# A change to a kernel

A Trainium2 kernel in Tile for eight cores. Each change is traced through the code before it is run; then its result is given, and at the end why.

## The inputs

From the reference program:

~~~python
kernel_name = 'mk_adj_resnorm_d2_adj_r2_a782b7'
_drawn_inputs = setup_float32
def setup_float32(seed: int=0):
    np.random.seed(seed)
    _w = jnp.asarray
    def _rec_inputs():
        import jax
        import jax.numpy as jnp
        _gk = jax.random.key(0)
        x = -0.0002928 + 1 * jax.random.normal(jax.random.fold_in(_gk, 1), (2048, 512), jnp.float32)
        _a = jax.random.bernoulli(jax.random.fold_in(_gk, 2), 0.00390625, (2048, 2048))
        _af = _a.astype(jnp.float32)
        adj = _af
        return (x, adj)
    x, adj = _rec_inputs()
    def _L0_gnn_setup():
        import jax, jax.numpy as jnp
        import numpy as np
        N = 2048
        D_IN = 512
        H = 16
        DH = D_IN // H
        ALPHA = 0.2
        MASK_VAL = -65500.0
        key = jax.random.key(0)
        ks = jax.random.split(key, 7)
        x = jax.random.normal(ks[0], (N, D_IN), dtype=jnp.float32)
        adj = jax.random.randint(ks[1], (N, N), 0, 2).astype(jnp.float32)
        s = 1.0 / np.sqrt(D_IN)
        W_seq = jax.random.normal(ks[2], (D_IN, D_IN), dtype=jnp.float32) * s
        a1 = jax.random.normal(ks[3], (DH,), dtype=jnp.float32) / np.sqrt(DH)
        a2 = jax.random.normal(ks[4], (DH,), dtype=jnp.float32) / np.sqrt(DH)
        W_out = jax.random.normal(ks[5], (D_IN, D_IN), dtype=jnp.float32) * s
        b_out = jax.random.normal(ks[6], (D_IN,), dtype=jnp.float32) * 0.01
        return {'x': x, 'adj': adj, 'W_seq': W_seq, 'a1': a1, 'a2': a2, 'W_out': W_out, 'b_out': b_out}
    _L0_gnn_all = _L0_gnn_setup()
    _L0_gnn_in = {k: v for k, v in _L0_gnn_all.items() if k in ('W_seq', 'a1', 'a2', 'W_out', 'b_out')}
    del _L0_gnn_all
    def _L1_gnn_setup():
        import jax, jax.numpy as jnp
        import numpy as np
        N = 4096
        D = 512
        def adjacent_mat(adj):
            adj = adj + jnp.eye(adj.shape[0], dtype=adj.dtype)
            deg = jnp.sum(adj, axis=1)
            dinv = jnp.where(deg > 0, deg ** (-0.5), 0.0).astype(adj.dtype)
            return dinv[:, None] * adj * dinv[None, :]
        key = jax.random.key(0)
        k1, k2 = jax.random.split(key)
        x = jax.random.normal(k1, (N, D), dtype=jnp.float32)
        Coefficient2 = 1e-08 * jnp.ones((N, N), dtype=jnp.float32)
        A = jax.random.uniform(k2, (N, N), dtype=jnp.float32)
        return {'x': x, 'Coefficient2': Coefficient2, 'A': A}
    _L1_gnn_all = _L1_gnn_setup()
    _L1_gnn_in = {k: v for k, v in _L1_gnn_all.items() if k in ()}
    del _L1_gnn_all
    return {'x': x, 'adj': adj, 'L0_gnn_W_seq': _L0_gnn_in['W_seq'], 'L0_gnn_a1': _L0_gnn_in['a1'], 'L0_gnn_a2': _L0_gnn_in['a2'], 'L0_gnn_W_out': _L0_gnn_in['W_out'], 'L0_gnn_b_out': _L0_gnn_in['b_out']}
def setup_float32(seed=0):
    import zlib
    import numpy as np
    out = dict(_drawn_inputs(seed))
    spreads = {}
    factors = {}
    for name, (base, spread) in spreads.items():
        noise = np.random.default_rng([zlib.crc32(name.encode()), seed]).standard_normal(out[name].shape)
        drawn = base * np.exp(spread * noise) if base else spread * noise
        out[name] = jnp.asarray(drawn.astype(out[name].dtype))
    for name, factor in factors.items():
        out[name] = (out[name] * factor).astype(out[name].dtype)
    return out
def setup_inputs():
    return {k: jnp.asarray(v).astype(jnp.bfloat16) for k, v in setup_float32(0).items()}
~~~

## The kernel

This version passes the check below.

~~~python
from contextlib import ExitStack
from concourse import mybir
import concourse.bass as bass
from concourse.masks import make_identity
BF = mybir.dt.bfloat16
F32 = mybir.dt.float32
ALU = mybir.AluOpType
ACTF = mybir.ActivationFunctionType
AX = mybir.AxisListType
N, D, H, DH = 2048, 512, 16, 32
R = 256
JT = 16
HE = 9
HA = H - HE
NP = 4
HV = DH + 1
VW = H * HV
FW = VW + 2 * H
GROUPS = [list(range(8))]
LN_EPS = 1e-5
CLAMP = 24.5
ITILES = ((0, 96), (96, 96), (192, 64))
NC = 4
CW = D // NC
def input_shard_spec():
    return {}
def kernel(tc, ins, outs):
    nc = tc.nc
    x_in, adj = ins["x"], ins["adj"]
    w_in, a1_in, a2_in = ins["L0_gnn_W_seq"], ins["L0_gnn_a1"], ins["L0_gnn_a2"]
    wo_in, b_in = ins["L0_gnn_W_out"], ins["L0_gnn_b_out"]
    out = outs[0]
    with ExitStack() as ctx:
        cst = ctx.enter_context(tc.tile_pool(name="cst", bufs=1))
        wk = ctx.enter_context(tc.tile_pool(name="wk", bufs=2))
        ps = ctx.enter_context(tc.tile_pool(name="ps", bufs=5, space=bass.MemoryType.PSUM))
        ap_ = ctx.enter_context(tc.tile_pool(name="ap_", bufs=1, space=bass.MemoryType.PSUM))
        sh = ctx.enter_context(tc.tile_pool(name="sh", bufs=1))
        big = ctx.enter_context(tc.tile_pool(name="big", bufs=2))
        ctx.enter_context(tc.manual_schedule())
        V, A, G, P = nc.vector, nc.scalar, nc.gpsimd, nc.tensor
        def bank(shape, dt, name):
            return ps.tile(shape, dt, name=name, tag="bank")
        def held(i, shape, dt, name):
            return ap_.tile(shape, dt, name=name, tag=f"att{i}")
        x_sb = cst.tile([128, 2, D], BF, name="x_sb")
        w_sb = cst.tile([128, 4, D], BF, name="w_sb")
        wo_sb = cst.tile([128, 4, D], BF, name="wo_sb")
        ar = cst.tile([128, 3, N], BF, name="ar")
        ac = cst.tile([128, JT, R], BF, name="ac")
        a12 = cst.tile([128, 2, DH], BF, name="a12")
        b_bc = cst.tile([128, D], BF, name="b_bc")
        pid_a = A.partition_id()
        A.dma_start(a12[:, 0, :], a1_in[:].partition_broadcast(128))
        A.dma_start(a12[:, 1, :], a2_in[:].partition_broadcast(128))
        for i in range(2):
            nc.sync.dma_start(w_sb[:, 2 * i:2 * i + 2], w_in.rearrange("(k p) f -> p k f", p=128)[:, 2 * i:2 * i + 2])
        pid = nc.sync.partition_id()
        nc.sync.dma_start(x_sb[:], x_in[bass.ds(pid * R, R), :].rearrange("(t p) f -> p t f", p=128))
        for q, (lo, n) in enumerate(ITILES):
            nc.sync.dma_start(ar[0:n, q, :], adj[bass.ds(pid * R + lo, n), :])
        zero = cst.tile([128, 512], BF, name="zero")
        V.memset(zero[:], 0.0)
        warm = bank([128, 512], F32, "warm")
        def keep_warm(n):
            for _ in range(n):
                P.matmul(warm[:], zero[:, 0:128], zero[:], start=True, stop=True)
        keep_warm(8)
        tiny = cst.tile([128, 1], F32, name="tiny")
        A.activation(tiny[:], zero[:, 0:1], ACTF.Exp)
        ident = cst.tile([128, 128], BF, name="ident")
        make_identity(nc, ident[:])
        ident2 = cst.tile([128, 128], BF, name="ident2")
        ones = cst.tile([128, 128], BF, name="ones")
        V.memset(ones[:], 1.0)
        mhalf = cst.tile([128, 2], F32, name="mhalf")
        V.memset(mhalf[:], -0.5)
        wa = cst.tile([128, 4, 112], BF, name="wa")
        V.memset(wa[:], 0.0)
        mr = sh.tile([128, 3, N], BF, name="mr", tag="b")
        V.memset(mr[64:96, 2, :], 0.0)
        V.tensor_scalar(out=ident2[:], in0=ident[:], scalar1=2.0, scalar2=None, op0=ALU.mult)
        dg = cst.tile([128, 3, HE, 96], BF, name="dg")
        G.memset(dg[64:96, 2], 0.0)
        G.memset(dg[96:112], -1.0)
        G.affine_select(out=dg[96:112].rearrange("p q h i -> p q h i"), in_=dg[96:112], compare_op=ALU.is_equal, fill=0.0, base=0,
                        pattern=[[0, 3], [-1, HE], [0, 96]], channel_multiplier=1)
        dm = cst.tile([128, DH], BF, name="dm")
        bm = cst.tile([128, 4], BF, name="bm")
        with nc.allow_low_precision("sums of an identity"):
            V.tensor_reduce(out=dm[:], in_=ident[:].rearrange("p (g d) -> p d g", d=DH), axis=AX.X, op=ALU.add)
            V.tensor_reduce(out=bm[:], in_=ident[:].rearrange("p (g d) -> p g d", d=DH), axis=AX.X, op=ALU.add)
        ad = cst.tile([128, 2, DH], BF, name="ad")
        V.tensor_tensor(out=ad[:], in0=a12[:], in1=dm[:].unsqueeze(1).to_broadcast([128, 2, DH]), op=ALU.mult)
        acol = cst.tile([128, 2], F32, name="acol")
        V.tensor_reduce(out=acol[:], in_=ad[:], axis=AX.X, op=ALU.add)
        blk = cst.tile([128, 2, 4], BF, name="blk")
        V.tensor_tensor(out=blk[:], in0=acol[:].unsqueeze(2).to_broadcast([128, 2, 4]), in1=bm[:].unsqueeze(1).to_broadcast([128, 2, 4]), op=ALU.mult)
        wT = cst.tile([128, 4, D], BF, name="wT")
        pw = [bank([128, 2, D], BF, f"pw{i}") for i in range(2)]
        for k in range(4):
            for c in range(4):
                P.transpose(pw[c // 2][:, c % 2, k * 128:(k + 1) * 128], w_sb[:, k, c * 128:(c + 1) * 128], ident[:])
        A.copy(wT[:, 0:2], pw[0][:])
        V.tensor_copy(wT[:, 2:4], pw[1][:])
        xT = cst.tile([128, 4, R], BF, name="xT")
        px = bank([128, 2, 4, 128], BF, "px")
        for t in range(2):
            for k in range(4):
                P.transpose(px[:, t, k, :], x_sb[:, t, k * 128:(k + 1) * 128], ident[:])
        for t in range(2):
            V.tensor_copy(xT[:, :, t * 128:(t + 1) * 128], px[:, t])
        pwa = bank([128, 4, 4, 2, 4], F32, "pwa")
        for k in range(4):
            for c in range(4):
                P.matmul(pwa[:, k, c], wT[:, c, k * 128:(k + 1) * 128], blk[:], start=True, stop=True, skip_group_check=True)
        V.tensor_copy(wa[:, :, 96:112].rearrange("p k (c g) -> p k c g", g=4), pwa[:, :, :, 1, :])
        s1w = cst.tile([128, 4, H], BF, name="s1w")
        A.copy(s1w[:].rearrange("p k (c g) -> p k c g", g=4), pwa[:, :, :, 0, :])
        A.copy(wa[:, :, 0:HA], s1w[:, :, HE:H])
        A.copy(wa[:, :, HA:H], s1w[:, :, 0:HE])
        seq = [held(t, [128, D], F32, f"seq{t}") for t in range(2)]
        sc = held(2, [128, 2, H], F32, "sc")
        def project(t):
            for k in range(4):
                P.matmul(seq[t][:], xT[:, k, t * 128:(t + 1) * 128], w_sb[:, k, :], start=(k == 0), stop=(k == 3))
        project(0)
        for t in range(2):
            for k in range(4):
                P.matmul(sc[:, t, :], xT[:, k, t * 128:(t + 1) * 128], wa[:, k, 96:112], start=(k == 0), stop=(k == 3), skip_group_check=True)
        sT_ps = bank([112, R], F32, "sT_ps")
        for k in range(4):
            P.matmul(sT_ps[:], wa[:, k, :], xT[:, k, :], start=(k == 0), stop=(k == 3))
        pc = bank([128, 3, HE], F32, "pc")
        for q, (lo, n) in enumerate(ITILES):
            for k in range(4):
                P.matmul(pc[0:n, q, :], xT[:, k, lo:lo + n], wa[:, k, HA:H], start=(k == 0), stop=(k == 3), skip_group_check=True)
        project(1)
        rm = cst.tile([128, 3], F32, name="rm")
        V.memset(rm[:], 1.0)
        rd_ = cst.tile([128, 3, 96], BF, name="rd_")
        ec = cst.tile([128, 3, HE], F32, name="ec")
        eb = cst.tile([128, 3, HE], BF, name="eb")
        def row_max(q):
            n = ITILES[q][1]
            V.tensor_scalar(out=mr[0:n, q, :], in0=ar[0:n, q, :], scalar1=-3e38, scalar2=None, op0=ALU.max, op1=ALU.max, accum_out=rm[0:n, q:q + 1])
        def row_mask(q):
            n = ITILES[q][1]
            V.tensor_scalar(out=mr[0:n, q, :], in0=ar[0:n, q, :], scalar1=rm[0:n, q:q + 1], scalar2=None, op0=ALU.is_equal)
        arT = cst.tile([128, JT, R], BF, name="arT")
        mT = cst.tile([128, JT, R], BF, name="mT")
        rmb = cst.tile([128, R], BF, name="rmb")
        ebc = cst.tile([128, HA, R], BF, name="ebc")
        def transpose_group(j4):
            pm = bank([128, 4, R], BF, "pm")
            for q, (lo, n) in enumerate(ITILES):
                for g in range(4):
                    jb = j4 * 4 + g
                    P.transpose(pm[:, g, lo:lo + n], ar[0:n, q, jb * 128:(jb + 1) * 128], ident[0:n, 0:n])
            A.copy(arT[:, j4 * 4:j4 * 4 + 4, :], pm[:])
        def mask_group(j4):
            V.tensor_tensor(out=mT[:, j4 * 4:j4 * 4 + 4, :], in0=arT[:, j4 * 4:j4 * 4 + 4, :], in1=rmb[:].unsqueeze(1).to_broadcast([128, 4, R]), op=ALU.is_equal)
        row_max(0)
        rT = cst.tile([128, R], BF, name="rT")
        s1c = cst.tile([HA, R], F32, name="s1c")
        eT = cst.tile([HA, R], BF, name="eT")
        mine_f = cst.tile([128, 2, FW // 2], F32, name="mine_f")
        every_f = sh.tile([128, 2, 8, FW // 2], F32, name="every_f", tag="a")
        mine = mine_f[:].bitcast(BF)
        every = every_f[:].bitcast(BF)
        mv = mine[:, :, 0:VW].rearrange("p t (h c) -> p t h c", c=HV)
        e1 = cst.tile([128, 2, H], F32, name="e1")
        rb = cst.tile([128, 2, H], BF, name="rb")
        mine2 = cst.tile([128, 2, HE, HV], BF, name="mine2")
        every2 = cst.tile([128, 2, 8, HE, HV], BF, name="every2")
        with tc.collective(replica_groups=GROUPS, shared_outs=[mr[96:112, q] for q in range(3)] + [t_[:, t] for t_ in (every_f, every2) for t in range(2)], sems=5) as cc:
            A.activation(e1[:], sc[:], ACTF.Exp)
            A.activation(rT[96:112], sT_ps[96:112], ACTF.Exp, scale=-0.8)
            rinc = 0
            for q in range(3):
                rinc += cc.remote_dma_broadcast_einops(mr[96:112, q].rearrange("p (r i) -> p r i", r=8), rT[96:112], remote_sem=cc.sems[2], repeat="R p f -> S p R f")
            cc.wait_inc(cc.sems[2], rinc, acquire=[mr[96:112, q] for q in range(3)])
            A.activation(rb[:], sc[:], ACTF.Exp, scale=-0.8)
            A.copy(mine_f[:, :, VW // 2:], rb[:])
            A.copy(mv[:, :, :, DH:HV], e1[:].unsqueeze(3))
            V.tensor_scalar(out=s1c[:], in0=sT_ps[0:HA], scalar1=0.8, scalar2=CLAMP, op0=ALU.mult, op1=ALU.min)
            for q, (lo, n) in enumerate(ITILES):
                V.tensor_scalar(out=ec[0:n, q], in0=pc[0:n, q, :], scalar1=0.8, scalar2=CLAMP, op0=ALU.mult, op1=ALU.min)
            for q, (lo, n) in enumerate(ITILES):
                A.activation(eb[0:n, q], ec[0:n, q], ACTF.Exp)
            A.activation(eT[:], s1c[:], ACTF.Exp)
            for t in range(2):
                V.tensor_tensor(out=mv[:, t, :, 0:DH], in0=seq[t][:].rearrange("p (h d) -> p h d", d=DH),
                                in1=e1[:, t].unsqueeze(2).to_broadcast([128, H, DH]), op=ALU.mult)
                inc = cc.remote_dma_broadcast_einops(every_f[:, t], mine_f[:, t], remote_sem=cc.sems[t], repeat="R p f -> S p R f")
                cc.wait_inc(cc.sems[t], inc, acquire=[every_f[:, t]])
                if t == 0:
                    row_max(1)
            for q, (lo, n) in enumerate(ITILES):
                G.affine_select(out=dg[0:n, q, :, 0:n], in_=eb[0:n, q].unsqueeze(2).to_broadcast([n, HE, n]), compare_op=ALU.is_equal,
                                fill=0.0, base=0, pattern=[[0, HE], [-1, n]], channel_multiplier=1)
            for t in range(2):
                G.tensor_tensor(out=mine2[:, t], in0=mv[:, t, 0:HE, :], in1=rb[:, t, 0:HE].unsqueeze(2).to_broadcast([128, HE, HV]), op=ALU.mult)
                inc = cc.remote_dma_broadcast_einops(every2[:, t], mine2[:, t], remote_sem=cc.sems[3 + t], repeat="R p h c -> S p R h c")
                cc.wait_inc(cc.sems[3 + t], inc, acquire=[every2[:, t]])
        row_max(2)
        row_mask(0)
        row_mask(1)
        row_mask(2)
        att = [held(i, [128, 512], F32, f"att{i}") for i in range(3)]
        transpose_group(0)
        for h in range(0, HA, 2):
            w = min(2, HA - h)
            pe = bank([128, 2, R], F32, "pe")
            for g in range(w):
                P.matmul(pe[:, g, :], ident[0:HA, h + g:h + g + 1].to_broadcast([HA, 128]), eT[:], start=True, stop=True)
            A.copy(ebc[:, h:h + w, :], pe[:, 0:w, :])
        for q, (lo, n) in enumerate(ITILES):
            A.activation(rd_[0:n, q, 0:n], ident[0:n, 0:n], ACTF.Copy, scale=rm[0:n, q:q + 1])
        for i in range(3):
            P.matmul(att[i][:], ident[:], zero[:], start=True, stop=False, skip_group_check=True)
        def spread_max():
            prm = bank([128, R], F32, "prm")
            for q, (lo, n) in enumerate(ITILES):
                P.matmul(prm[:, lo:lo + n], ones[0:n, :], rd_[0:n, q, 0:n], start=True, stop=True, skip_group_check=True)
            V.tensor_copy(rmb[:], prm[:])
            mask_group(0)
        def acc(t, h):
            return att[t][:, h * HV:(h + 1) * HV] if h < 15 else att[2][:, t * HV:(t + 1) * HV]
        pp = [None] * JT
        def where(s):
            t_, r_ = s // 8, s % 8
            return t_, r_, 2 * r_ + t_
        def masks(s, q):
            lo, n = ITILES[q]
            jb = where(s)[2]
            cuts = (0, 5, HE) if n == 96 else (0, 8, HE)
            for h0, h1 in zip(cuts, cuts[1:]):
                pm = bank([128, 512], F32, "pmask")
                P.matmul(pm[:, 0:(h1 - h0) * n], mr[0:112, q, jb * 128:(jb + 1) * 128], dg[0:112, q, h0:h1, 0:n], start=True, stop=True)
                A.activation(pp[s][:, h0:h1, lo:lo + n], pm[:, 0:(h1 - h0) * n].rearrange("p (h i) -> p h i", i=n), ACTF.Relu)
        def others(s):
            t_, r_, jb = where(s)
            v = every[:, t_, r_, :]
            u = big.tile([128, HA, R], BF, name="u")
            cut = H - (2 if s == 0 else NP)
            for h in list(range(cut, H)) + list(range(HE, cut)):
                V.tensor_scalar(out=u[:, h - HE, :], in0=ebc[:, h - HE, :], scalar1=every_f[:, t_, r_, VW // 2 + h:VW // 2 + h + 1], scalar2=None, op0=ALU.max)
            for lo, hi, eng in ((cut, H, G), (HE, cut, V)):
                eng.tensor_tensor(out=pp[s][:, lo:hi, :], in0=u[:, lo - HE:hi - HE, :],
                                  in1=mT[:, jb, :].unsqueeze(1).to_broadcast([128, hi - lo, R]), op=ALU.mult)
        def av(s, t, heads):
            t_, r_, jb = where(s)
            for h in heads:
                P.matmul(acc(t, h), pp[s][:, h, t * 128:(t + 1) * 128], every[:, t_, r_, h * HV:(h + 1) * HV], start=False, stop=(s == JT - 1), skip_group_check=True)
        def av2(s, t):
            P.matmul(att[t][:, 0:HE * HV], mT[:, where(s)[2], t * 128:(t + 1) * 128], every2[:, s // 8, s % 8].rearrange("p h c -> p (h c)"), start=False, stop=False, skip_group_check=True)
        sT = ac
        def sym(j0, j1, eng):
            eng.tensor_tensor(out=sT[:, j0:j1], in0=arT[:, j0:j1], in1=ac[:, j0:j1], op=ALU.add)
        pp[0] = big.tile([128, H, R], BF, name="p")
        masks(0, 0)
        masks(0, 1)
        spread_max()
        masks(0, 2)
        others(0)
        transpose_group(1)
        pp[1] = big.tile([128, H, R], BF, name="p")
        masks(1, 0)
        masks(1, 1)
        for s in range(JT):
            if 0 < s < JT - 1:
                pp[s + 1] = big.tile([128, H, R], BF, name="p")
                masks(s + 1, 0)
            for t in range(2):
                av(s, t, range(HE, H))
            if 0 < s < JT - 1:
                masks(s + 1, 1)
            late = [s - 2] if s < JT - 1 else [s - 2, s - 1, s]
            for t in range(2):
                if t == 1 and s + 1 < JT:
                    masks(s + 1, 2)
                for sl in late:
                    if sl >= 0:
                        av2(sl, t)
                av(s, t, range(HE))
            if s in (0, 1):
                transpose_group(2 + s)
            if s + 1 < JT:
                others(s + 1)
            if s == 2:
                A.dma_start(ac[:], adj[:, bass.ds(pid_a * R, R)].rearrange("(k p) i -> p k i", p=128))
                A.dma_start(wo_sb[:], wo_in.rearrange("(k p) f -> p k f", p=128))
                A.dma_start(b_bc[:], b_in[:].partition_broadcast(128))
            if s in (0, 2, 4):
                mask_group(1 + s // 2)
            if s in (6, 8, 10, 12):
                sym(2 * s - 12, 2 * s - 8, V)
        dgr = bank([128, 2], F32, "dgr")
        for t in range(2):
            for jb in range(JT):
                P.matmul(dgr[:, t:t + 1], sT[:, jb, t * 128:(t + 1) * 128], ones[:, 0:1], start=(jb == 0), stop=(jb == JT - 1), skip_group_check=True)
        def layernorm(src):
            st = wk.tile([128, 6], F32, name="st")
            V.bn_stats(out=st[:], in_=src)
            mv_ = wk.tile([128, 2], F32, name="mv_")
            V.bn_aggr(out=mv_[:], in_=st[:])
            rstd = wk.tile([128, 1], F32, name="rstd")
            rs = wk.tile([128, 1], F32, name="rs")
            V.tensor_scalar(out=rs[:], in0=mv_[:, 1:2], scalar1=LN_EPS, scalar2=None, op0=ALU.add)
            G.tensor_tensor(out=rstd[:], in0=rs[:], in1=mhalf[:, 0:1], op=ALU.pow)
            return mv_[:, 0:1], rstd[:]
        hb = cst.tile([128, 2, D], BF, name="hb")
        hT = cst.tile([128, 4, R], BF, name="hT")
        x1 = cst.tile([128, 2, D], F32, name="x1")
        xs = cst.tile([128, 2, D], BF, name="xs")
        deg = cst.tile([128, 2], F32, name="deg")
        pos = cst.tile([128, 2], F32, name="pos")
        dinv = cst.tile([128, 2], F32, name="dinv")
        hdinv = cst.tile([128, 2], F32, name="hdinv")
        ph, ys = [], []
        for t in range(2):
            rec = wk.tile([128, H], F32, name="rec")
            ph.append(bank([128, 4, 128], BF, "ph"))
            for src, h0, n in ((att[t][:, 0:15 * HV], 0, 15), (att[2][:, t * HV:(t + 1) * HV], 15, 1)):
                sv = src.rearrange("p (h c) -> p h c", c=HV)
                V.reciprocal(rec[:, h0:h0 + n].unsqueeze(2), sv[:, :, DH:HV])
                V.tensor_tensor(out=hb[:, t, h0 * DH:(h0 + n) * DH].rearrange("p (h d) -> p h d", d=DH), in0=sv[:, :, 0:DH],
                                in1=rec[:, h0:h0 + n].unsqueeze(2).to_broadcast([128, n, DH]), op=ALU.mult)
            for k in range(4):
                P.transpose(ph[t][:, k, :], hb[:, t, k * 128:(k + 1) * 128], ident[:])
            A.copy(hT[:, :, t * 128:(t + 1) * 128], ph[t][:])
        for t in range(2):
            y = bank([128, D], F32, f"y{t}")
            P.matmul(y[:], ident[:], b_bc[:], start=True, stop=False)
            for k in range(4):
                P.matmul(y[:], hT[:, k, t * 128:(t + 1) * 128], wo_sb[:, k, :], start=False, stop=(k == 3))
            ys.append(y)
        V.tensor_scalar(out=deg[:], in0=dgr[:], scalar1=0.5, scalar2=1.0, op0=ALU.mult, op1=ALU.add)
        V.tensor_scalar(out=pos[:], in0=deg[:], scalar1=0.0, scalar2=None, op0=ALU.is_gt)
        V.tensor_scalar(out=deg[:], in0=deg[:], scalar1=1e-30, scalar2=None, op0=ALU.max)
        G.tensor_tensor(out=dinv[:], in0=deg[:], in1=mhalf[:], op=ALU.pow)
        V.tensor_tensor(out=dinv[:], in0=dinv[:], in1=pos[:], op=ALU.mult)
        V.tensor_scalar(out=hdinv[:], in0=dinv[:], scalar1=0.5, scalar2=None, op0=ALU.mult)
        warm = bank([128, 512], F32, "warm2")
        keep_warm(18)
        zp = [bank([128, D], F32, f"zp{it}") for it in range(2)]
        for it in range(2):
            P.matmul(zp[it][:], ident[:], zero[:], start=True, stop=False, skip_group_check=True)
        xa = sh.tile([128, 2, 8, D], BF, name="xa", tag="a")
        qq = [wk.tile([128, D], F32, name="qq") for _ in range(2)]
        tn = [wk.tile([128, D], F32, name="tn") for _ in range(2)]
        rd = [wk.tile([128, 1], F32, name="rd") for _ in range(2)]
        stat = [None, None]
        def elu_a(t):
            A.activation(tn[t][:], ys[t][:], ACTF.Exp)
            V.scalar_tensor_tensor(out=qq[t][:], in0=ys[t][:], scalar=0.0, in1=x_sb[:, t, :], op0=ALU.max, op1=ALU.add)
        def elu_b(t):
            V.scalar_tensor_tensor(out=qq[t][:], in0=tn[t][:], scalar=1.0, in1=qq[t][:], op0=ALU.min, op1=ALU.add)
        with tc.collective(replica_groups=GROUPS, shared_outs=[xa[:, t, :, c * 256:(c + 1) * 256] for t in range(2) for c in range(2)], sems=4) as cc:
            def send(t):
                V.tensor_tensor(out=rd[t][:], in0=stat[t][1], in1=dinv[:, t:t + 1], op=ALU.mult)
                V.tensor_scalar(out=xs[:, t], in0=qq[t][:], scalar1=stat[t][0], scalar2=rd[t][:], op0=ALU.subtract, op1=ALU.mult)
                for c in range(2):
                    f = slice(c * 256, (c + 1) * 256)
                    inc = cc.remote_dma_broadcast_einops(xa[:, t, :, f], xs[:, t, f], remote_sem=cc.sems[2 * t + c], repeat="R p f -> S p R f")
                    cc.wait_inc(cc.sems[2 * t + c], inc, acquire=[xa[:, t, :, f]])
            elu_a(0)
            elu_b(0)
            stat[0] = layernorm(qq[0][:])
            elu_a(1)
            send(0)
            elu_b(1)
            stat[1] = layernorm(qq[1][:])
            send(1)
        for t in range(2):
            V.tensor_scalar(out=x1[:, t, :], in0=qq[t][:], scalar1=stat[t][0], scalar2=stat[t][1], op0=ALU.subtract, op1=ALU.mult)
        z = cst.tile([128, NC, 2, CW], BF, name="z")
        za = sh.tile([128, NC, 8, 2, CW], BF, name="za", tag="b")
        def gemm1(t, it, f, last):
            for r in range(8):
                P.matmul(zp[it][:, f], sT[:, 2 * r + t, it * 128:(it + 1) * 128], xa[:, t, r, f], start=False, stop=(last and r == 7), skip_group_check=True)
        for c in range(2):
            for it in range(2):
                gemm1(0, it, slice(c * 256, (c + 1) * 256), False)
        for it in range(2):
            P.matmul(zp[it][:], ident2[:], xs[:, it, :], start=False, stop=False, skip_group_check=True)
        with tc.collective(replica_groups=GROUPS, shared_outs=[za[:, c] for c in range(NC)], sems=NC) as cc:
            for c in range(NC):
                f = slice(c * CW, (c + 1) * CW)
                for it in range(2):
                    gemm1(1, it, f, True)
                    V.tensor_scalar(out=z[:, c, it, :], in0=zp[it][:, f], scalar1=hdinv[:, it:it + 1], scalar2=None, op0=ALU.mult)
                inc = cc.remote_dma_broadcast_einops(za[:, c], z[:, c], remote_sem=cc.sems[c], repeat="R p t f -> S p R t f")
                cc.wait_inc(cc.sems[c], inc, acquire=[za[:, c]])
        o = cst.tile([128, 2, D], BF, name="o")
        oa = sh.tile([128, 2, 8, D], BF, name="oa", tag="a")
        yps = [held(t, [128, D], F32, f"yp{t}") for t in range(2)]
        def gemm2(t, c):
            for jb in range(JT):
                P.matmul(yps[t][:, c * CW:(c + 1) * CW], arT[:, jb, t * 128:(t + 1) * 128], za[:, c, jb // 2, jb % 2, :],
                         start=(jb == 0), stop=(jb == JT - 1), skip_group_check=True)
        ov = out.rearrange("(r t p) f -> p t r f", t=2, p=128)
        with tc.collective(replica_groups=GROUPS, shared_outs=[oa[:, 0], oa[:, 1]], sems=2) as cc:
            for t, order in enumerate((((0, 0), (0, 1), (1, 0), (0, 2), (0, 3)), ((1, 1), (1, 2), (1, 3)))):
                for tt, c in order:
                    gemm2(tt, c)
                q2 = wk.tile([128, D], F32, name="q2", tag="qq")
                V.tensor_tensor(out=q2[:], in0=yps[t][:], in1=x1[:, t, :], op=ALU.add)
                mean, rstd = layernorm(q2[:])
                V.tensor_scalar(out=o[:, t, :], in0=q2[:], scalar1=mean, scalar2=rstd, op0=ALU.subtract, op1=ALU.mult)
                inc = cc.remote_dma_broadcast_einops(oa[:, t], o[:, t], remote_sem=cc.sems[t], repeat="R p f -> S p R f")
                cc.wait_inc(cc.sems[t], inc, acquire=[oa[:, t]])
        for t in range(2):
            nc.sync.dma_start(ov[:, t], oa[:, t])
~~~

## The check

Each version is built for the chip and then run in the instruction-level simulator with its race detector on. The run must end, and the outputs must be finite and agree with the reference within bounds. A version can fail by a data race, a semaphore race, a deadlock, NaN or inf, wrong values, a read of memory that it has not written, or a refusal by the build. The simulator fills memory that was never written with NaN and refuses most reads of bytes that still belong to an earlier tile. Tile gives a tile its slot at its first write; tiles of one tag take their slots in the order in which the code first writes them, while other ready work may be reordered; a deadlock over slots is found when the kernel is built. The race detector takes semaphore waits and drains, with what follows from them, as order. Queue order serves between TensorE's matmuls and transposes, except in the row-tile case below; on another engine it does not order a compute instruction's write after an earlier compute instruction's read, whatever the distance. It also counts as data races, when nothing orders them, two engines on one PSUM bank and 32-partition quadrant, reads included; two matmuls from different row tiles of one tiling mode into one bank and quadrant; and two Pool instructions in which different Q7 cores both read or both write the same 16 partitions, the cores being counted from each operand's start partition. A wait on an engine's compute instruction covers its earlier compute instructions. Most reads of SBUF or PSUM bytes last written under another tensor's name are refused, padding included.

## Change 1, to the kernel above

~~~diff
--- before.py
+++ after.py
@@ -2,6 +2,7 @@
 from concourse import mybir
 import concourse.bass as bass
 from concourse.masks import make_identity
+from concourse.replica_groups import get_cc_xor_peer_info
 BF = mybir.dt.bfloat16
 F32 = mybir.dt.float32
 ALU = mybir.AluOpType
@@ -401,6 +402,7 @@
                 P.matmul(yps[t][:, c * CW:(c + 1) * CW], arT[:, jb, t * 128:(t + 1) * 128], za[:, c, jb // 2, jb % 2, :],
                          start=(jb == 0), stop=(jb == JT - 1), skip_group_check=True)
         ov = out.rearrange("(r t p) f -> p t r f", t=2, p=128)
+        G.memset(oa[:].rearrange("p t r f -> p (t r f)"), 0.0)
         with tc.collective(replica_groups=GROUPS, shared_outs=[oa[:, 0], oa[:, 1]], sems=2) as cc:
             for t, order in enumerate((((0, 0), (0, 1), (1, 0), (0, 2), (0, 3)), ((1, 1), (1, 2), (1, 3)))):
                 for tt, c in order:
@@ -409,7 +411,16 @@
                 V.tensor_tensor(out=q2[:], in0=yps[t][:], in1=x1[:, t, :], op=ALU.add)
                 mean, rstd = layernorm(q2[:])
                 V.tensor_scalar(out=o[:, t, :], in0=q2[:], scalar1=mean, scalar2=rstd, op0=ALU.subtract, op1=ALU.mult)
-                inc = cc.remote_dma_broadcast_einops(oa[:, t], o[:, t], remote_sem=cc.sems[t], repeat="R p f -> S p R f")
-                cc.wait_inc(cc.sems[t], inc, acquire=[oa[:, t]])
-        for t in range(2):
-            nc.sync.dma_start(ov[:, t], oa[:, t])
+                for arm in tc.SwitchCoreId([mybir.EngineType.Pool], n=128):
+                    rank = arm.logical % 8
+                    if rank:
+                        to = get_cc_xor_peer_info(arm.logical, rank, node_id_4=arm.node_id_4)
+                        cc.remote_dma(oa[:, t, rank, :], o[:, t, :], remote_sem=cc.sems[t], pid=to.peer_pid,
+                                      routing_id=to.peer_routing_id, dma_engine_mask=to.peer_dma_mask)
+                    else:
+                        if t == 0:
+                            cc.wait_entry_barrier(synchronizes=[oa[:, 0], oa[:, 1]])
+                        inc = sum(bin(get_cc_xor_peer_info(arm.logical + k, k, node_id_4=arm.node_id_4).peer_dma_mask).count("1") for k in range(1, 8))
+                        cc.wait_inc(cc.sems[t], inc, acquire=[oa[:, t]])
+                nc.sync.dma_start(ov[:, t, 0], o[:, t])
+                nc.sync.dma_start(ov[:, t, 1:], oa[:, t, 1:])
~~~

### Trace

1. The hunks, in order.
- Import of `get_cc_xor_peer_info`: a Python helper, no memory.
- `G.memset(oa[:]...)`: the Pool engine writes all of `oa`, [128, 2·8·512] bf16, tag "a" of pool `sh`.
- The broadcast into `oa[:, t]` goes. A `tc.SwitchCoreId` on Pool replaces it, with `rank = arm.logical % 8`, point-to-point `cc.remote_dma` on `cc.sems[t]`, and a wait in one arm only.
- The output stores move inside the collective and split in two: `ov[:, t, 0]` from `o`, and `ov[:, t, 1:]` from `oa[:, t, 1:]`.

2. Slot of `oa`. Is the slot free when the memset runs, and is Pool able to reach it? Tag "a" was held by `every_f`, then `xa`. The last reads of `xa` are the `gemm1(1, it, f, True)` matmuls of the z collective, which stand before the memset in the code. Pool must finish the z waits, and those need z from every core, not `oa`. No cycle appears. The size is 2·8·512·2 = 16384 bytes per partition, unchanged. SBUF is legal for Pool. The memset also gives every byte the name `oa`, so the later store of `oa[:, t, 1:]` on a core that receives nothing does not meet unwritten bytes or bytes of `xa`.

3. Pool neighbours. After the memset comes `layernorm`'s `pow` on `rs` and `mhalf`, which touches other bytes. Neither op shares a written operand with the memset, and all operands start at partition 0, so no Pool-to-Pool hazard arises between them.

4. Who sends to whom, by hand for one node.
- Logical 1: rank 1, peer 1 xor 1 = 0, destination `oa[:, t, 1, :]`.
- Logical 4: rank 4, peer 4 xor 4 = 0, destination `oa[:, t, 4, :]`.
- Logical 7: rank 7, peer 0, destination `oa[:, t, 7, :]`.
- Logical 0: rank 0, sends nothing and waits.

The name says xor, but the offset used is the core's own rank, so the peer is core 0 in every case. This is a gather to core 0, not an exchange. Seven senders fill seven distinct slots of core 0, so no two remote writes overlap. Slot 0 of `oa` stays zero on core 0, and its rows come from `o` directly.

5. Semaphore count. The wait on core 0 sums `bin(mask).count("1")` over k = 1..7 for `get_cc_xor_peer_info(arm.logical + k, k, ...)`. The sender k calls the helper with the same logical id and offset, so the masks match if `node_id_4` matches on the node. The two trips use `cc.sems[0]` and `cc.sems[1]`, so increments of trip 1 cannot fill the wait of trip 0. Whether one remote DMA adds one per engine of its mask is decided in code that is not printed. The Trainium skill's page on DMA says that a DMA's semaphore counts the engines that finish independently, each engine's increment landing after its data; a popcount fits that picture but is not proven by it. The wait is for the full sum, so partial arrivals do not satisfy it.

6. Entry order. Could core 3 write `oa[:, 0, 3]` on core 0 before core 0's memset has finished? The collective names `oa[:, 0]` and `oa[:, 1]` in `shared_outs`, and the memset stands before the `with`. Core 0 sends nothing, so it calls `cc.wait_entry_barrier(...)` itself, once, at t = 0. No explicit call stands in the sending arms; whether `remote_dma` takes the barrier in each arm is left out of the printed lines, and no guess is made.

7. Removed wait. The old code had a `cc.wait_inc` on every core. In cores 1..7 nothing increments `cc.sems[t]` now, so the missing wait there leaves no hang. On core 0 the store of `oa[:, t, 1:]` follows the wait with `acquire=[oa[:, t]]` in the code, and Tile sees that access to `oa`, so the read is ordered after the arrivals. The send only reads `o[:, t, :]`, and so does the store from `o`; trip 1 writes `o[:, 1]`, a different part, so nothing overwrites bytes being sent.

8. Output on core 0. `ov` is `"(r t p) f -> p t r f"`, so row = r·256 + t·128 + p. Core r's `o[p, t]` holds row r·256 + t·128 + p, since `x_sb` is loaded from `pid * R`. Slot r of core 0 holds core r's rows. `ov[:, t, 0]` receives core 0's `o`. All 2048 rows are right on core 0. The destination shapes agree: [128, 512] and [128, 7, 512].

9. Output on the other cores. Take core 3 at t = 0. `nc.sync.dma_start(ov[:, t, 0], o[:, t])` stands outside the switch, so it runs on core 3 too. Rows 0..127 of core 3's `out` receive core 3's own result, which belongs at rows 768..895. Then `ov[:, t, 1:]` receives `oa[:, 0, 1:]`, which on core 3 no peer has written: it still holds the zeros of the memset. Rows 256..383 and every later t = 0 block are zero. At t = 1 the same happens. Core 7 behaves likewise. So seven of eight cores end with a finite `out` that holds one misplaced block and seven blocks of zeros, where the previous version gave each core all 2048 rows through the broadcast.

10. Does anything later repair those cores? No send leaves core 0 and no line follows the two stores. The layernorm output has unit spread, so zeros are far outside any bound. No printed line says that only core 0's `out` is compared; `outs[0]` has the same full shape everywhere.

11. Weighing. The gather into core 0 is consistent in slots, shapes and counts as far as the printed lines go, and the memset keeps the other cores finite. The certain finding is that cores 1..7 store zeros and one misplaced block. If the comparison takes every core's output, finite but wrong values follow on every schedule. If only core 0 is compared, the version would pass, with the remote write into `oa` after its memset as the riskiest access and the entry barrier, if `remote_dma` takes it in each arm, as what closes it. The forecast is wrong values, held with moderate confidence.

Verdict before the run: it gives wrong values (chance of passing: 42 in 100).

### Result

The version passed the check.

## Why change 1 passed

A near version read memory that it had not written, or went out of bounds:

~~~text
concourse.bass_interp.WorkerFailure: Worker process crashed during simulation: 3 (exit code 1), 5 (exit code 1), 6 (exit code 1), 7 (exit code 1)
Worker 3 raised RuntimeError: Attempt to read data for sbuf tensor oa_1698 (id: 107) accessed memory that's potentially conflicting with
- xa_1534 (line 351, id: 89)
(The other workers' errors are in this exception's `raised`, and on stderr.)
~~~

From that version to this one:

~~~diff
--- before.py
+++ after.py
@@ -403,4 +403,5 @@
                          start=(jb == 0), stop=(jb == JT - 1), skip_group_check=True)
         ov = out.rearrange("(r t p) f -> p t r f", t=2, p=128)
+        G.memset(oa[:].rearrange("p t r f -> p (t r f)"), 0.0)
         with tc.collective(replica_groups=GROUPS, shared_outs=[oa[:, 0], oa[:, 1]], sems=2) as cc:
             for t, order in enumerate((((0, 0), (0, 1), (1, 0), (0, 2), (0, 3)), ((1, 1), (1, 2), (1, 3)))):
~~~

The new stores run on every core. `nc.sync.dma_start(ov[:, t, 1:], oa[:, t, 1:])` stands after the switch, but remote data reaches only core 0: in the `if rank:` arms, offset `rank` from logical `rank` gives peer 0. On cores 1 to 7 no peer writes slots 1 to 7 of `oa`, which reuses the tag "a" bytes of `xa`.

The near version differs by one line, and its message says so: worker 3's read for `oa` met bytes potentially conflicting with `xa`; workers 5, 6 and 7 crashed too. `G.memset(oa[:]...)` writes all 16384 bytes per partition under the name `oa`, so those cores store zeros. The rule comes from the check's statement and the message.

Core 0 holds the data. The seven senders write seven different slots, the collective's entry barrier likely keeps them after its memset, and `acquire=[oa[:, t]]` makes the store wait. The store stands after the join, so it waits for the largest count over the arms, to which the join pads cores 1 to 7: no hang.

Since those cores end with misplaced rows and zeros, the pass means that their `out` did not decide the comparison, likely core 0's alone; no printed line says so.

On a chip. No chip run of this version is shown, and a pass in the simulator leaves that open.

The trace in hindsight. Steps 9 and 10 describe the contents of cores 1 to 7 rightly, then step 11 lets them fail the check. It assumed without support that every core's `out` is compared; step 10 itself noted that no printed line settles this. The printed design leaned the other way: only the rank 0 arm has `cc.wait_entry_barrier` and `cc.wait_inc`, all sends go to core 0, and the memset's only use is to make the other cores' stores legal reads. That forms a deliberate gather.

Step 7 gives a wrong reason for cores 1 to 7: "nothing increments `cc.sems[t]` now, so the missing wait there leaves no hang". The store after the switch depends on `oa` and waits for the largest count over the arms; the join's padding prevents the hang. Step 2 named the memset's role correctly, but its "Pool must finish the z waits" is false: `cc.wait_inc` by default only declares a count and holds no engine, so the memset does not wait for z to arrive, but, among others, for the earlier accesses to its slot, such as the `gemm1` reads of `xa`. Its finding of no cycle stands. The second doubt, of step 6, did not come true in this run.

To carry over. When a broadcast becomes a gather to one core, check that the other cores' later reads of the landing buffer meet bytes written under its own name, and settle which core's output counts before calling their contents a fault.
